# A change to a kernel

A Trainium2 kernel in Tile. Each change is traced through the code before it is run; then its result is given, and at the end why.

## The inputs

From the reference program:

~~~python
kernel_name = 'mk_prb_d2_jaxref_r8_89f004'
~~~

The reference program's inputs, by name, type and shape:

~~~text
L0_attn_x: float32 [2, 1024, 128]
L0_attn_bv_q: float32 [16, 8]
L0_attn_bv_k: float32 [16, 8]
L0_attn_bv_v: float32 [16, 8]
L0_ffn_gw: float32 [128, 32]
L0_ffn_gb: float32 [32]
L0_ffn_w1: float32 [32, 128, 64]
L0_ffn_b1: float32 [32, 64]
L0_ffn_w3: float32 [32, 128, 64]
L0_ffn_b3: float32 [32, 64]
L0_ffn_w2: float32 [32, 64, 128]
L0_ffn_b2: float32 [32, 128]
L0_ffn_sw1: float32 [128, 128]
L0_ffn_sb1: float32 [128]
L0_ffn_sw3: float32 [128, 128]
L0_ffn_sb3: float32 [128]
L0_ffn_sw2: float32 [128, 128]
L0_ffn_sb2: float32 [128]
L1_attn_pos_emb_k: float32 [256, 8]
L1_attn_Wq: float32 [128, 128]
L1_attn_Wk: float32 [128, 128]
L1_attn_Wv: float32 [128, 128]
L1_attn_Wproj: float32 [128, 128]
L1_ffn_gate_w: float32 [16, 128]
L1_ffn_gate_bias: float32 [16]
L1_ffn_gate_proj: float32 [16, 176, 128]
L1_ffn_up_proj: float32 [16, 176, 128]
L1_ffn_down_proj: float32 [16, 128, 176]
L1_ffn_shared_gate_w: float32 [352, 128]
L1_ffn_shared_up_w: float32 [352, 128]
L1_ffn_shared_down_w: float32 [128, 352]
~~~

## The kernel

This version passes the check below. Parts that the changes do not touch are left out, as marked.

~~~python
import math
from contextlib import ExitStack
import concourse.bass as bass
import concourse.tile as tile
from concourse import mybir
from concourse.masks import make_identity
from concourse._compat import with_exitstack
F32 = mybir.dt.float32
AF = mybir.ActivationFunctionType
ALU = mybir.AluOpType
AX = mybir.AxisListType
PSUM = bass.MemoryType.PSUM
DRAM = bass.MemoryType.DRAM
P = 128
D = 128
B = 2
T = 1024
NT = T // P
TB = 512
NB = T // TB
H = 16
HD = D // H
NS = 4
NG = 4
EPS = 1e-5
BIG = 3.0e38
E0, I0, K0, G0, KG0 = 32, 64, 4, 8, 4
E1, I1, K1, G1, KG1 = 16, 176, 4, 4, 2
M0 = E0 * I0 // P
M1 = E1 * I1 // P
SH1 = 2 * I1
W = 512
NEAR = 3 * P
RAD = 128
@with_exitstack
def fused_layers_kernel(ctx: ExitStack, tc: tile.TileContext, a: dict, out: bass.AP):
    nc = tc.nc
    const = ctx.enter_context(tc.tile_pool(name="const", bufs=1))
    moe_pool = tc.tile_pool(name="moe", bufs=2, side="right")
# ... lines 40 to 48 stand in the diff
    def big():
        return psum["big"].tile([P, 2, TB], F32, tag="big", name="big")
# ... lines 51 to 75 stand in the diff
    gw = load(l0, "gw", [P, E0])
    gb = load_row(l0, "gb", E0)
    w1 = load(l0, "w1", [P, E0 * I0])
    w3 = load(l0, "w3", [P, E0 * I0])
    b1 = load(l0, "b1", [P, M0])
    b3 = load(l0, "b3", [P, M0])
    w2 = load(l0, "w2", [P, M0, D], a["w2"].rearrange("(m p) d -> p m d", p=P))
    b2 = load(l0, "b2", [E0, D])
    sw1 = load(l0, "sw1", [P, D])
    sb1 = load(l0, "sb1", [P, 1])
    sw3 = load(l0, "sw3", [P, D])
# ... lines 87 to 106 stand in the diff
    ident = const.tile([P, P], F32, tag="ident", name="ident")
    make_identity(nc, ident)
    mask = const.tile([P, NS], F32, tag="mask", name="mask")
    nc.vector.tensor_reduce(
        mask, ident.rearrange("p (r s d) -> p s r d", r=NG, s=NS), AX.XY, ALU.add
    )
    def sign(src, name):
        pos_ = const.tile([P, 1], F32, tag=name + "p", name=name + "p")
        neg_ = const.tile([P, 1], F32, tag=name + "n", name=name + "n")
        sg = const.tile([P, 1], F32, tag=name + "s", name=name + "s")
        nc.vector.tensor_scalar(pos_, src, 0.0, None, ALU.is_gt)
        nc.vector.tensor_scalar(neg_, src, 0.0, None, ALU.is_lt)
        nc.vector.tensor_sub(sg, pos_, neg_)
        return sg
    sq, sk, sv = sign(bvq, "sq"), sign(bvk, "sk"), sign(bvv, "sv")
    sqk = const.tile([P, 1], F32, tag="sqk", name="sqk")
    nc.vector.tensor_mul(sqk, sq, sk)
    mqk = const.tile([P, NS], F32, tag="mqk", name="mqk")
    nc.vector.tensor_scalar(mqk, mask, sqk, None, ALU.mult)
    msv = const.tile([P, NS], F32, tag="msv", name="msv")
    nc.vector.tensor_scalar(msv, mask, sv, None, ALU.mult)
    posd = const.tile([P, 2 * RAD], F32, tag="posd", name="posd")
    lo_col, hi_col = pos[:, RAD:RAD + 1], pos[:, RAD - 1:RAD]
    nc.vector.tensor_scalar(posd[:, 0:RAD], pos[:, RAD:2 * RAD], lo_col, None, ALU.subtract)
    nc.vector.tensor_scalar(posd[:, RAD:2 * RAD], pos[:, 0:RAD], lo_col, None, ALU.subtract)
    aux = [(HD * s + HD) % 32 for s in range(NS)]
    is_aux = const.tile([P, NS], F32, tag="is_aux", name="is_aux")
    not_aux = const.tile([P, NS], F32, tag="not_aux", name="not_aux")
    pick = const.tile([P, D], F32, tag="pick", name="pick")
    for s in range(NS):
        rows = ident.rearrange("p (r c) -> p r c", r=NG)[:, :, aux[s]:aux[s] + 1]
        nc.vector.tensor_reduce(is_aux[:, s:s + 1], rows, AX.XY, ALU.add)
        nc.vector.tensor_copy(
            pick.rearrange("p (r s d) -> p r s d", r=NG, s=NS)[:, :, s, :],
            rows.to_broadcast([P, NG, HD]),
        )
    nc.vector.tensor_scalar(not_aux, is_aux, -1.0, 1.0, ALU.mult, ALU.add)
    k_add = const.tile([P, 2, NS], F32, tag="k_add", name="k_add")
    for i, col in enumerate((lo_col, hi_col)):
        nc.vector.tensor_scalar(k_add[:, i, :], not_aux, col, None, ALU.mult)
        nc.vector.tensor_add(k_add[:, i, :], k_add[:, i, :], is_aux)
    rev = const.tile([P, E0], F32, tag="rev", name="rev")
    nc.gpsimd.iota(rev, [[-1, E0]], base=E0, channel_multiplier=0,
                   allow_small_or_imprecise_dtypes=True)
    def layernorm(x, xn, pool):
        st = pool.tile([P, NT, 6], F32, tag="ln_st", name="ln_st")
        mv = pool.tile([P, NT, 2], F32, tag="ln_mv", name="ln_mv")
        for i in range(NT):
            nc.vector.bn_stats(st[:, i, :], x[:, i, :])
            nc.vector.bn_aggr(mv[:, i, :], st[:, i, :])
        var = pool.tile([P, NT], F32, tag="ln_var", name="ln_var")
        root = pool.tile([P, NT], F32, tag="ln_root", name="ln_root")
        t = pool.tile([P, NT], F32, tag="ln_t", name="ln_t")
        rstd = pool.tile([P, NT], F32, tag="ln_rstd", name="ln_rstd")
        nc.vector.tensor_scalar(var, mv[:, :, 1], EPS, None, ALU.add)
        nc.scalar.activation(root, var, AF.Sqrt)
        nc.vector.reciprocal(t, root)
        nc.vector.tensor_mul(t, t, var)
        nc.vector.tensor_add(t, t, root)
        nc.vector.tensor_scalar(t, t, 0.5, None, ALU.mult)
        nc.vector.reciprocal(rstd, t)
        for i in range(NT):
            nc.vector.tensor_scalar(
                xn[:, i * D:(i + 1) * D], x[:, i, :], mv[:, i, 0:1], rstd[:, i:i + 1],
                ALU.subtract, ALU.mult,
            )
    def transpose_tokens(xn, xT):
        for q in range(NB):
            ps = quads(small())
            for i in range(4):
                t = 4 * q + i
                nc.tensor.transpose(ps[:, i, :], xn[:, t * D:(t + 1) * D], ident)
            dst = quads(xT[:, q * TB:(q + 1) * TB])
            if q % 2:
                nc.scalar.copy(dst, ps)
            else:
                nc.vector.tensor_copy(dst, ps)
    def spread(col, n):
        return col.unsqueeze(2).to_broadcast([P, col.shape[1], n])
    def top_k(work, n_rows, n, k, pool, tag):
        picked = pool.tile([P, n_rows, n], F32, tag=tag + "p", name=tag + "p")
        best = pool.tile([P, n_rows], F32, tag=tag + "b", name=tag + "b")
# ... lines 189 to 197 stand in the diff
            else:
                one = pool.tile([P, n_rows, n], F32, tag=tag + "o", name=tag + "o")
            nc.vector.tensor_tensor(one, eq, spread(best, n), ALU.is_equal)
            if j:
                nc.vector.tensor_add(picked, picked, one)
            if j < k - 1:
                nc.vector.scalar_tensor_tensor(work, one, -BIG, work, ALU.mult, ALU.add)
        return picked
    def top_groups(sc, n, g, k, pool, tag):
        v = sc.rearrange("p t (g m) -> p (t g) m", g=g)
        names = ["hi", "lo", "hj", "lj"]
        t = {m: pool.tile([P, NT * g], F32, tag=tag + m, name=tag + m) for m in names}
        nc.vector.tensor_tensor(t["hi"], v[:, :, 0], v[:, :, 1], ALU.max)
# ... lines 211 to 223 stand in the diff
            nc.tensor.matmul(ps[:, i, :], xT[:, i * P:(i + 1) * P], w, start=True, stop=True)
        return ps
    def combine_weights_out(cw, n, pool, rows, b):
        cwT = pool.tile([n, T], F32, tag="cwT", name="cwT", bufs=2)
        for q in range(NB):
            ps = quads(small())
            for i in range(4):
                nc.tensor.transpose(ps[0:n, i, :], cw[:, 4 * q + i, :], ident)
            nc.vector.tensor_copy(quads(cwT[:, q * TB:(q + 1) * TB]), ps[0:n])
        nc.sync.dma_start(rows[:, b * T:(b + 1) * T], cwT)
        return cwT
    def keep_rows(eng, dst, y, rows, first):
        if first:
# ... lines 237 to 291 stand in the diff
        work = l0.tile([P, NT, E0], F32, tag="work", name="work")
        nc.vector.tensor_tensor(sc, ps, gb.unsqueeze(1).to_broadcast([P, NT, E0]), ALU.add)
        nc.vector.tensor_reduce(red, sc, AX.X, ALU.max)
        nc.vector.tensor_tensor(sc, sc, spread(red, E0), ALU.subtract)
        nc.scalar.activation(sc, sc, AF.Exp)
# ... lines 297 to 303 stand in the diff
        kw = keep.rearrange("p t g -> p (t g)").unsqueeze(2).to_broadcast(wide)
        dw = drop.rearrange("p t g -> p (t g)").unsqueeze(2).to_broadcast(wide)
# ... lines 306 to 382 stand in the diff
        while lo < end:
            e = lo // I1
            hi = min(end, (e + 1) * I1)
# ... lines 386 to 429 stand in the diff
    LEAD = 10
    full, head, near, qa, negmax, yacc, probs = {}, {}, {}, {}, {}, {}, {}
    attn = {}
    zeros = l1.tile([P, P - 1], F32, tag="zeros", name="zeros")
    nc.vector.memset(zeros, 0.0)
    N_BOUNCE = 10
    bounces = []
    for i in range(N_BOUNCE):
        t = dram.tile([NG, P, W], F32, tag=f"bounce{i}", name=f"bounce{i}")
        for r in range(NG):
            nc.sync.dma_start(t[r, :, 0:P - 1], zeros)
        bounces.append(t)
    for s in range(NS):
        for i in range(4):
            t = l1.tile([P, D], F32, tag=f"negmax{s}{i}", name=f"negmax{s}{i}")
            nc.gpsimd.memset(t, 0.0)
            negmax[s, i] = t
    def rows_of(r):
        return slice(32 * r, 32 * r + 32)
    def projections(b):
        qf = l1.tile([P, T], F32, tag="qf", name="qf")
        kf = l1.tile([P, T], F32, tag="kf", name="kf")
        v = l1.tile([P, NT, D], F32, tag="vf", name="vf")
        for q in range(NB):
            c = slice(q * TB, (q + 1) * TB)
            ps = small()
            nc.tensor.matmul(ps, wq, xT1[b][:, c], start=True, stop=True)
            nc.scalar.mul(qf[:, c], ps, 1.0 / math.sqrt(HD))
            ps = small()
            nc.tensor.matmul(ps, wk, xT1[b][:, c], start=True, stop=True)
            nc.vector.tensor_copy(kf[:, c], ps)
            ps = quads(small())
            for i in range(4):
                t = q * TB + i * P
                nc.tensor.matmul(ps[:, i, :], xT1[b][:, t:t + P], wv, start=True, stop=True)
            nc.scalar.copy(v[:, 4 * q:4 * q + 4, :], ps)
        full[b] = qf, kf, v
        attn[b] = [l1.tile([P, T], F32, tag=name, name=name) for name in ("attn1", "sums")]
    def operands(b, s):
        qf, kf, v = full[b]
        qs = l1.tile([P, T], F32, tag="qs", name="qs", bufs=2)
        nc.vector.tensor_scalar(qs, qf, mask[:, s:s + 1], None, ALU.mult)
        ks = []
        for i, name in enumerate(("kls", "khs")):
            t = l1.tile([P, T], F32, tag=name, name=name, bufs=2)
            nc.vector.tensor_scalar(t, kf, not_aux[:, s:s + 1], k_add[:, i, s:s + 1], ALU.mult, ALU.add)
            ks.append(t)
        vs = l1.tile([P, NT, D], F32, tag="vs", name="vs", bufs=2)
        nc.gpsimd.tensor_copy(vs, v)
        ones = vs.rearrange("p t (r c) -> p t r c", r=NG)[:, :, :, aux[s]:aux[s] + 1]
        nc.gpsimd.memset(ones, 1.0)
        head[b, s] = qs, ks[0], ks[1], vs
    n_rel = [0]
    def positions(n, pair):
        b, s, q = groups[n]
        qs = head[b, s][0]
        ps = [small().rearrange("p (j w) -> p j w", j=2) for _ in range(NG)]
        for j in range(2):
            t = q * TB + (2 * pair + j) * P
            for r in range(NG):
                g = rows_of(r)
                nc.tensor.matmul(ps[r][:, j, :], qs[g, t:t + P], posd[g, :], start=True, stop=True)
        rel = l1.tile([P, 2, NG, NEAR], F32, tag="rel", name="rel", bufs=2)
        for r in range(NG):
            nc.scalar.copy(rel[:, :, r, 0:2 * RAD], ps[r])
        for j in range(2):
            nc.gpsimd.tensor_copy(
                rel[:, j, :, 2 * RAD:NEAR],
                rel[:, j, :, 2 * RAD - 1:2 * RAD].to_broadcast([P, NG, NEAR - 2 * RAD]),
            )
        for j in range(2):
# ... lines 501 to 505 left out
            t = l1.tile([P, NG, NEAR], F32, tag="near", name="near", bufs=8)
            skew = bass.AP(bounce.tensor, bounce.offset + P - 1, [[W - 1, P], [P * W, NG], [1, NEAR]])
            nc.sync.dma_start(t, skew)
            near[n, 2 * pair + j] = t
    def spans(lo, hi, cut):
        c = min(max(lo, cut), hi)
        return [(lo, c, 0)] * (lo < c) + [(c, hi, 1)] * (c < hi)
    maxima = {}
    def scan(n, i, half):
        b, s, q = groups[n]
        qs, kl, kh, _ = head[b, s]
        qt = 4 * q + i
        ps = [small() for _ in range(NG)]
        lo, hi = 4 * half, 4 * half + 4
        for k0, k1, far in spans(lo, hi, qt + 2):
            for r in range(NG):
                g = rows_of(r)
                nc.tensor.matmul(
                    ps[r][:, (k0 - lo) * P:(k1 - lo) * P], qs[g, qt * P:(qt + 1) * P],
                    (kh if far else kl)[g, k0 * P:k1 * P], start=True, stop=True,
                )
        if half == 0:
            maxima[n, i] = l1.tile([P, NG, 4], F32, tag="maxima", name="maxima", bufs=3), []
        mx, used = maxima[n, i]
        n0, n1 = max(lo, qt - 1), min(hi, qt + 2)
        if n0 >= n1:
            pieces = [(lo, hi, False)]
        else:
            pieces = [(lo, n0, False)] * (lo < n0) + [(n0, n1, True)] + [(n1, hi, False)] * (n1 < hi)
        for k0, k1, close in pieces:
            slot = len(used)
            used.append(slot)
            for r in range(NG):
                part = ps[r][:, (k0 - lo) * P:(k1 - lo) * P]
                if close:
                    junk = l1.tile([P, NEAR], F32, tag="junk", name="junk")
                    w0 = (k0 - (qt - 1)) * P
                    nc.vector.tensor_tensor_reduce(
                        junk[:, 0:(k1 - k0) * P], part, near[n, i][:, r, w0:w0 + (k1 - k0) * P],
                        1.0, -BIG, ALU.add, ALU.max, mx[:, r, slot:slot + 1],
                    )
                else:
                    nc.vector.tensor_reduce(mx[:, r, slot:slot + 1], part, AX.X, ALU.max)
        if half == 1:
            out_ = negmax[s, i].rearrange("p (r c) -> p r c", r=NG)[:, :, aux[s]]
            nc.vector.tensor_reduce(out_, mx[:, :, 0:len(used)], AX.X, ALU.max, negate=True)
    def augment(n):
        b, s, q = groups[n]
        ps = small()
        for i in range(4):
            nc.tensor.matmul(
                ps[:, i * P:(i + 1) * P], negmax[s, i], ident, is_transpose=True, start=True, stop=True
            )
        t = l1.tile([P, TB], F32, tag="qa", name="qa", bufs=2)
        nc.vector.tensor_add(t, head[b, s][0][:, q * TB:(q + 1) * TB], ps)
        qa[n] = t
    def scores(n, kt):
        b, s, q = groups[n]
        _, kl, kh, _ = head[b, s]
        ps = [small() for _ in range(NG)]
        close = [i for i in range(4) if abs(4 * q + i - kt) <= 1]
        for r in range(NG):
            for i in close:
                w0 = (kt - (4 * q + i) + 1) * P
                nc.tensor.matmul(
                    ps[r][:, i * P:(i + 1) * P], near[n, i][:, r, w0:w0 + P], ident,
                    is_transpose=True, start=(i == close[0]), stop=False, skip_group_check=True,
                )
        cut = min(max(kt - 1 - 4 * q, 0), 4)
        parts = [(0, cut, kh)] * (cut > 0) + [(cut, 4, kl)] * (cut < 4)
        for m, (i0, i1, k) in enumerate(parts):
            for r in range(NG):
                g = rows_of(r)
                nc.tensor.matmul(
                    ps[r][:, i0 * P:i1 * P], k[g, kt * P:(kt + 1) * P], qa[n][g, i0 * P:i1 * P],
                    start=(m == 0 and not close), stop=(m == len(parts) - 1), skip_group_check=True,
                )
        p = l1.tile([P, NG, TB], F32, tag="p", name="p", bufs=2)
        for r in range(NG):
            nc.scalar.activation(p[:, r, :], ps[r], AF.Exp)
        probs[n, kt] = p
    def values(n, kt):
        b, s, q = groups[n]
        vs = head[b, s][3]
        if kt == 0:
            yacc[n] = acc()
        y = yacc[n]
        for r in range(NG):
            nc.tensor.matmul(
                y[rows_of(r), :], vs[:, kt, rows_of(r)], probs[n, kt][:, r, :],
                start=(kt == 0), stop=(kt == NT - 1),
            )
    def unload(n):
        b, s, q = groups[n]
        yu = l1.tile([P, TB], F32, tag="yu", name="yu")
        nc.scalar.copy(yu, yacc[n])
        for dst, rows in zip(attn[b], (mask, is_aux)):
            keep_rows(nc.vector, dst[:, q * TB:(q + 1) * TB], yu, rows[:, s:s + 1], s == 0)
    def finish(b, q):
        y, sums = attn[b]
        for i in range(4):
            c = slice(q * TB + i * P, q * TB + (i + 1) * P)
            ps = small()
            nc.tensor.matmul(ps[:, 0:P], pick, sums[:, c], start=True, stop=True)
            inv = l1.tile([P, P], F32, tag="inv", name="inv", bufs=2)
            nc.vector.reciprocal(inv, ps[:, 0:P])
            nc.vector.tensor_mul(y[:, c], y[:, c], inv)
    def project(b, q):
        y = attn[b][0]
        o = l1.tile([P, 4, D], F32, tag="o", name="o", bufs=2)
        ps = quads(small())
        for i in range(4):
            c = slice(q * TB + i * P, q * TB + (i + 1) * P)
            nc.tensor.matmul(ps[:, i, :], y[:, c], wp, start=True, stop=False)
            nc.tensor.matmul(ps[:, i, :], yT1[b][:, c], ident, start=False, stop=True)
        nc.vector.tensor_add(o, x2s[b][:, 4 * q:4 * q + 4, :], ps)
        nc.sync.dma_start(out[b, q * TB:(q + 1) * TB, :].rearrange("(i p) d -> p i d", p=P), o)
    begin = {}
    def at_step(t, f, *args):
        begin.setdefault(t, []).append((f, args))
    for n, (b, s, q) in enumerate(groups):
# ... lines 627 to 633 left out
    for n, (b, s, q) in enumerate(groups):
        for kt in range(NT):
            at_step(8 * n + kt, scores, n, kt)
# ... lines 637 to 639 left out
        for kt in range(NT):
            at_step(8 * n + kt + 1, values, n, kt)
        at_step(8 * n + NT + 1, unload, n)
        if s == NS - 1:
            at_step(8 * n + NT + 3, finish, b, q)
            at_step(8 * n + NT + 5, project, b, q)
    with tc.manual_schedule(engines={mybir.EngineType.PE}):
        for t in sorted(begin):
            for f, args in begin[t]:
                f(*args)
def kernel(**inputs):
    import numpy as np
    import concourse.bacc as bacc
    from concourse.bass_utils import run_bass_kernel_spmd
    g = {k: np.asarray(v) for k, v in inputs.items()}
    f0, f1 = "L0_ffn_", "L1_ffn_"
    laid = {
        "x": g["L0_attn_x"],
        "bv_q": g["L0_attn_bv_q"].reshape(D, 1),
        "bv_k": g["L0_attn_bv_k"].reshape(D, 1),
        "bv_v": g["L0_attn_bv_v"].reshape(D, 1),
        "gw": g[f0 + "gw"],
        "gb": g[f0 + "gb"],
        "w1": g[f0 + "w1"].transpose(1, 0, 2).reshape(D, E0 * I0),
        "b1": g[f0 + "b1"].reshape(M0, P).T,
        "w3": g[f0 + "w3"].transpose(1, 0, 2).reshape(D, E0 * I0),
        "b3": g[f0 + "b3"].reshape(M0, P).T,
        "w2": g[f0 + "w2"].reshape(E0 * I0, D),
        "b2": g[f0 + "b2"],
        "sw1": g[f0 + "sw1"],
        "sb1": g[f0 + "sb1"].reshape(P, 1),
        "sw3": g[f0 + "sw3"],
        "sb3": g[f0 + "sb3"].reshape(P, 1),
        "sw2": g[f0 + "sw2"],
        "sb2": g[f0 + "sb2"].reshape(P, 1),
        "posT": g["L1_attn_pos_emb_k"].T,
        "wq": g["L1_attn_Wq"].T,
        "wk": g["L1_attn_Wk"].T,
        "wv": g["L1_attn_Wv"].T,
        "wp": g["L1_attn_Wproj"].T,
        "gate_w": g[f1 + "gate_w"].T,
        "gate_b": g[f1 + "gate_bias"],
        "gproj": g[f1 + "gate_proj"].reshape(E1 * I1, D).T,
        "uproj": g[f1 + "up_proj"].reshape(E1 * I1, D).T,
        "dproj": g[f1 + "down_proj"].transpose(0, 2, 1).reshape(E1 * I1, D),
        "sgw": g[f1 + "shared_gate_w"].T,
        "suw": g[f1 + "shared_up_w"].T,
        "sdw": g[f1 + "shared_down_w"].T,
    }
    nc = bacc.Bacc("TRN2", target_bir_lowering=False, num_devices=1)
    arrays, args = {}, {}
    for name, v in laid.items():
        v = np.ascontiguousarray(v)
        arrays[f"in_{name}_dram"] = v
        args[name] = nc.dram_tensor(
            f"in_{name}_dram", v.shape, mybir.dt.from_np(v.dtype), kind="ExternalInput"
        ).ap()
    out = nc.dram_tensor("out_0_dram", (B, T, D), F32, kind="ExternalOutput").ap()
# ... lines 698 to 701 left out
~~~

## The check

Each version is built for the chip and then run in the instruction-level simulator with its race detector on. The run must end, and the outputs must be finite and agree with the reference within bounds. A version can fail by a data race, a semaphore race, a deadlock, NaN or inf, wrong values, a read of memory that it has not written, or a refusal by the build. The simulator fills memory that was never written with NaN and refuses most reads of bytes that still belong to an earlier tile. Tile gives a tile its slot at its first write; tiles of one tag take their slots in the order in which the code first writes them, while other ready work may be reordered; a deadlock over slots is found when the kernel is built.

## Change 1, to the kernel above

~~~diff
--- before.py
+++ after.py
@@ -40,9 +40,9 @@
     moe = moe_pool.__enter__()
     dram = ctx.enter_context(tc.tile_pool(name="dram", bufs=1, space=DRAM))
     psum = {}
-    def psum_pools(n_big, n_acc, n_sm):
+    def psum_pools(n_big, n_acc, n_ffn, n_sm):
         held = ExitStack()
-        for name, n in (("big", n_big), ("acc", n_acc), ("sm", n_sm)):
+        for name, n in (("big", n_big), ("acc", n_acc), ("ffn", n_ffn), ("sm", n_sm)):
             if n:
                 psum[name] = held.enter_context(tc.tile_pool(name=f"ps_{name}{n_sm}", bufs=n, space=PSUM))
         return held
@@ -51,25 +51,25 @@
     def acc():
         return psum["acc"].tile([P, TB], F32, tag="acc", name="acc")
     def small():
+        if "sm" not in psum:
+            return big()[:, 0, :]
         return psum["sm"].tile([P, TB], F32, tag="sm", name="sm")
     def quads(t):
         return t.rearrange("p (i c) -> p i c", c=P)
-    banks = psum_pools(3, 1, 1)
+    banks = psum_pools(3, 1, 1, 0)
     w1_pool = tc.tile_pool(name="w1pool", bufs=1, side="right")
     l1w = w1_pool.__enter__()
     l0_pool = tc.tile_pool(name="l0", bufs=1)
     l0 = l0_pool.__enter__()
-    xs = []
-    for b in range(B):
-        xb = l0.tile([P, NT, D], F32, tag=f"x{b}", name=f"x{b}")
-        nc.sync.dma_start(xb, a["x"][b].rearrange("(i p) d -> p i d", p=P))
-        xs.append(xb)
-    def load(pool, name, shape, src=None, eng=None):
+    def load(pool, name, shape, src=None):
         t = pool.tile(shape, F32, tag=name, name=name)
-        (eng or nc.scalar).dma_start(t, a[name] if src is None else src)
+        nc.sync.dma_start(t, a[name] if src is None else src)
         return t
     def load_row(pool, name, n):
         return load(pool, name, [P, n], a[name].partition_broadcast(P))
+    xs = [l0.tile([P, NT, D], F32, tag=f"x{b}", name=f"x{b}") for b in range(B)]
+    for b in range(B):
+        nc.sync.dma_start(xs[b], a["x"][b].rearrange("(i p) d -> p i d", p=P))
     bvq = load(const, "bv_q", [P, 1])
     bvk = load(const, "bv_k", [P, 1])
     bvv = load(const, "bv_v", [P, 1])
@@ -87,20 +87,20 @@
     sb3 = load(l0, "sb3", [P, 1])
     sw2 = load(l0, "sw2", [P, D])
     sb2 = load(l0, "sb2", [P, 1])
-    wq = load(const, "wq", [P, D], eng=nc.sync)
-    wk = load(const, "wk", [P, D], eng=nc.sync)
-    wv = load(const, "wv", [P, D], eng=nc.sync)
-    wp = load(const, "wp", [P, D], eng=nc.sync)
-    gate_w = load(l1w, "gate_w", [P, E1], eng=nc.sync)
-    gate_b = load(l1w, "gate_b", [P, E1], a["gate_b"].partition_broadcast(P), eng=nc.sync)
-    gproj = load(l1w, "gproj", [P, E1 * I1], eng=nc.sync)
-    uproj = load(l1w, "uproj", [P, E1 * I1], eng=nc.sync)
-    dproj = load(l1w, "dproj", [P, M1, D], a["dproj"].rearrange("(m p) d -> p m d", p=P), eng=nc.sync)
-    sgw = load(l1w, "sgw", [P, SH1], eng=nc.sync)
-    suw = load(l1w, "suw", [P, SH1], eng=nc.sync)
+    gate_w = load(l1w, "gate_w", [P, E1])
+    gate_b = load_row(l1w, "gate_b", E1)
+    gproj = load(l1w, "gproj", [P, E1 * I1])
+    uproj = load(l1w, "uproj", [P, E1 * I1])
+    dproj = load(l1w, "dproj", [P, M1, D], a["dproj"].rearrange("(m p) d -> p m d", p=P))
+    sgw = load(l1w, "sgw", [P, SH1])
+    suw = load(l1w, "suw", [P, SH1])
     sdw = l1w.tile([P, 3, D], F32, tag="sdw", name="sdw")
     nc.sync.dma_start(sdw[:, 0:2, :], a["sdw"][0:256, :].rearrange("(m p) d -> p m d", p=P))
     nc.sync.dma_start(sdw[0:SH1 - 256, 2, :], a["sdw"][256:SH1, :])
+    wq = load(const, "wq", [P, D])
+    wk = load(const, "wk", [P, D])
+    wv = load(const, "wv", [P, D])
+    wp = load(const, "wp", [P, D])
     pos = const.tile([P, 2 * RAD], F32, tag="pos", name="pos")
     for m in range(H):
         nc.sync.dma_start(pos[m * HD:(m + 1) * HD, :], a["posT"])
@@ -189,9 +189,11 @@
         eq = pool.tile([P, n_rows, n], F32, tag=tag + "e", name=tag + "e")
         order = rev[:, E0 - n:E0].unsqueeze(1).to_broadcast([P, n_rows, n])
         for j in range(k):
+            yield
             nc.vector.tensor_reduce(best, work, AX.X, ALU.max)
             nc.vector.tensor_tensor(eq, work, spread(best, n), ALU.is_equal)
             nc.vector.tensor_tensor(eq, eq, order, ALU.mult)
+            yield
             nc.vector.tensor_reduce(best, eq, AX.X, ALU.max)
             if j == 0:
                 one = picked
@@ -211,13 +213,14 @@
         nc.vector.tensor_tensor(t["lo"], v[:, :, 0], v[:, :, 1], ALU.min)
         nc.vector.tensor_tensor(t["hj"], v[:, :, 2], v[:, :, 3], ALU.max)
         nc.vector.tensor_tensor(t["lj"], v[:, :, 2], v[:, :, 3], ALU.min)
+        yield
         nc.vector.tensor_tensor(t["lo"], t["lo"], t["lj"], ALU.max)
         nc.vector.tensor_tensor(t["lj"], t["hi"], t["hj"], ALU.min)
         nc.vector.tensor_tensor(t["lo"], t["lo"], t["lj"], ALU.max)
         nc.vector.tensor_tensor(t["hi"], t["hi"], t["hj"], ALU.max)
         gs = pool.tile([P, NT, g], F32, tag=tag + "gs", name=tag + "gs")
         nc.vector.tensor_add(gs.rearrange("p t g -> p (t g)"), t["hi"], t["lo"])
-        return top_k(gs, NT, g, k, pool, tag + "k")
+        return (yield from top_k(gs, NT, g, k, pool, tag + "k"))
     def gate_logits(xT, w, n):
         ps = small()[:, 0:NT * n].rearrange("p (t n) -> p t n", n=n)
         for i in range(NT):
@@ -237,55 +240,60 @@
             eng.tensor_scalar(dst, y, rows, None, ALU.mult)
         else:
             eng.scalar_tensor_tensor(dst, y, rows, dst, ALU.mult, ALU.add)
-    def ffn_block(units, xT, tok, yT, bias_mm, out_bias, add=None):
-        y = acc()
-        n = len(units)
-        held = []
-        def close(i):
-            m, h, w2m = held[i]
-            nc.tensor.matmul(y, w2m, h[0:m], start=(i == 0), stop=(i == n - 1 and bias_mm is None))
-        for i, (m, wa, wb, w2m, ba, bb, rows) in enumerate(units):
-            if rows is not None:
-                cb = moe.tile([P, TB], F32, tag="cb", name="cb", bufs=3)
-                for lo, hi, src in rows:
-                    nc.sync.dma_start(cb[lo:hi, :], src[tok:tok + TB].partition_broadcast(hi - lo))
-            hh = big()
-            nc.tensor.matmul(hh[0:m, 0, :], wa, xT, start=True, stop=True)
-            nc.tensor.matmul(hh[0:m, 1, :], wb, xT, start=True, stop=True)
-            if i:
-                close(i - 1)
-            sg = moe.tile([P, TB], F32, tag="sg", name="sg")
-            t = moe.tile([P, TB], F32, tag="t", name="t")
-            h = moe.tile([P, TB], F32, tag="h", name="h", bufs=3)
-            if ba is None:
-                nc.scalar.activation(sg[0:m], hh[0:m, 0, :], AF.Sigmoid)
-                nc.vector.tensor_mul(t[0:m], hh[0:m, 0, :], sg[0:m])
-                nc.vector.tensor_mul(h[0:m], hh[0:m, 1, :], t[0:m])
+    units, opened, closed = [], [], [0]
+    def ffn_block(parts, xT, tok, yT, bias_mm, out_bias):
+        held = {}
+        for i, part in enumerate(parts):
+            units.append((part, xT, tok, held, i == 0, i == len(parts) - 1, yT, bias_mm, out_bias))
+    def open_unit():
+        (m, wa, wb, w2m, ba, bb, rows), xT, tok = units[len(opened)][:3]
+        if rows is not None:
+            cb = moe.tile([P, TB], F32, tag="cb", name="cb", bufs=4)
+            for lo, hi, src in rows:
+                nc.sync.dma_start(cb[lo:hi, :], src[tok:tok + TB].partition_broadcast(hi - lo))
+        hh = big()
+        nc.tensor.matmul(hh[0:m, 0, :], wa, xT, start=True, stop=True)
+        nc.tensor.matmul(hh[0:m, 1, :], wb, xT, start=True, stop=True)
+        sg = moe.tile([P, TB], F32, tag="sg", name="sg")
+        t = moe.tile([P, TB], F32, tag="t", name="t")
+        h = moe.tile([P, TB], F32, tag="h", name="h", bufs=4)
+        if ba is None:
+            nc.scalar.activation(sg[0:m], hh[0:m, 0, :], AF.Sigmoid)
+            nc.vector.tensor_mul(t[0:m], hh[0:m, 0, :], sg[0:m])
+            nc.vector.tensor_mul(h[0:m], hh[0:m, 1, :], t[0:m])
+        else:
+            nc.scalar.activation(sg[0:m], hh[0:m, 0, :], AF.Sigmoid, bias=ba)
+            nc.vector.scalar_tensor_tensor(t[0:m], hh[0:m, 0, :], ba, sg[0:m], ALU.add, ALU.mult)
+            nc.vector.scalar_tensor_tensor(h[0:m], hh[0:m, 1, :], bb, t[0:m], ALU.add, ALU.mult)
+        if rows is not None:
+            nc.gpsimd.tensor_mul(h[0:m], h[0:m], cb[0:m])
+        opened.append(h)
+    def close_unit():
+        (m, _, _, w2m, _, _, _), _, _, held, first, last, yT, bias_mm, out_bias = units[closed[0]]
+        h = opened[closed[0]]
+        opened[closed[0]] = None
+        closed[0] += 1
+        if first:
+            held["y"] = psum["ffn"].tile([P, TB], F32, tag="ffn", name="ffn")
+        y = held["y"]
+        nc.tensor.matmul(y, w2m, h[0:m], start=first, stop=last and bias_mm is None)
+        if last:
+            if bias_mm is not None:
+                nc.tensor.matmul(y, bias_mm[0], bias_mm[1], start=False, stop=True)
+            if out_bias is not None:
+                nc.vector.tensor_scalar(yT, y, out_bias, None, ALU.add)
             else:
-                nc.scalar.activation(sg[0:m], hh[0:m, 0, :], AF.Sigmoid, bias=ba)
-                nc.vector.scalar_tensor_tensor(t[0:m], hh[0:m, 0, :], ba, sg[0:m], ALU.add, ALU.mult)
-                nc.vector.scalar_tensor_tensor(h[0:m], hh[0:m, 1, :], bb, t[0:m], ALU.add, ALU.mult)
-            if rows is not None:
-                nc.gpsimd.tensor_mul(h[0:m], h[0:m], cb[0:m])
-            held.append((m, h, w2m))
-        close(n - 1)
-        if bias_mm is not None:
-            nc.tensor.matmul(y, bias_mm[0], bias_mm[1], start=False, stop=True)
-        if out_bias is not None:
-            nc.vector.scalar_tensor_tensor(yT, y, out_bias, add, ALU.add, ALU.add)
-        else:
-            nc.scalar.copy(yT, y)
+                nc.scalar.copy(yT, y)
     cw0_rows = dram.tile([E0, B * T], F32, tag="cw0", name="cw0")
     cw1_rows = dram.tile([E1, B * T], F32, tag="cw1", name="cw1")
-    xn0, xT0, cwT0 = [], [], []
-    for b in range(B):
-        xn = l0.tile([P, T], F32, tag=f"xn{b}", name=f"xn{b}")
-        xT = l0.tile([P, T], F32, tag=f"xT{b}", name=f"xT{b}")
-        layernorm(xs[b], xn, l0)
-        transpose_tokens(xn, xT)
-        xn0.append(xn)
-        xT0.append(xT)
-    for b in range(B):
+    xn0, xT0, cwT0 = {}, {}, {}
+    def normed0(b):
+        xn0[b] = l0.tile([P, T], F32, tag=f"xn{b}", name=f"xn{b}")
+        layernorm(xs[b], xn0[b], l0)
+    def turned0(b):
+        xT0[b] = l0.tile([P, T], F32, tag=f"xT{b}", name=f"xT{b}")
+        transpose_tokens(xn0[b], xT0[b])
+    def gate0(b):
         ps = gate_logits(xT0[b], gw, E0)
         sc = l0.tile([P, NT, E0], F32, tag="sc", name="sc")
         red = l0.tile([P, NT], F32, tag="red", name="red")
@@ -297,7 +305,7 @@
         nc.vector.tensor_reduce(red, sc, AX.X, ALU.add)
         nc.vector.reciprocal(red, red)
         nc.vector.tensor_tensor(sc, sc, spread(red, E0), ALU.mult)
-        keep = top_groups(sc, E0, G0, KG0, l0, "g0")
+        keep = yield from top_groups(sc, E0, G0, KG0, l0, "g0")
         drop = l0.tile([P, NT, G0], F32, tag="drop", name="drop")
         nc.vector.tensor_scalar(drop, keep, -1.0, BIG, ALU.add, ALU.mult)
         wide = [P, NT * G0, E0 // G0]
@@ -306,77 +314,79 @@
         w4 = work.rearrange("p t (g m) -> p (t g) m", g=G0)
         nc.vector.tensor_tensor(w4, sc.rearrange("p t (g m) -> p (t g) m", g=G0), kw, ALU.mult)
         nc.vector.tensor_tensor(w4, w4, dw, ALU.add)
-        picked = top_k(work, NT, E0, K0, l0, "e0")
+        picked = yield from top_k(work, NT, E0, K0, l0, "e0")
         nc.vector.tensor_mul(picked, picked, sc)
-        cwT0.append(combine_weights_out(picked, E0, l0, cw0_rows, b))
-    units0 = [
-        (P, w1[:, m * P:(m + 1) * P], w3[:, m * P:(m + 1) * P], w2[:, m, :], b1[:, m:m + 1], b3[:, m:m + 1],
-         [(0, I0, cw0_rows[2 * m]), (I0, P, cw0_rows[2 * m + 1])])
-        for m in range(M0)
-    ] + [(P, sw1, sw3, sw2, sb1, sb3, None)]
-    def sigmoid_attention(b, attn):
-        pending = None
-        for s in range(NS):
-            qm = l0.tile([P, T], F32, tag="qm", name="qm", bufs=2)
-            nc.vector.tensor_scalar(qm, xT0[b], mqk[:, s:s + 1], None, ALU.mult)
-            for q in range(NB):
-                y = acc()
-                last = 4 * (q + 1) - 1
-                for kt in range(last + 1):
-                    off = max(0, kt * P - q * TB)
-                    halves = [big(), big()]
-                    for r in (2, 3, 0, 1):
-                        g = slice(32 * r, 32 * r + 32)
-                        nc.tensor.matmul(
-                            halves[r // 2][:, r % 2, off:TB], xT0[b][g, kt * P:(kt + 1) * P],
-                            qm[g, q * TB + off:(q + 1) * TB], start=True, stop=True,
-                        )
-                    at = l0.tile([P, NG, TB], F32, tag="at", name="at", bufs=3)
-                    for i, sc in enumerate(halves):
-                        nc.scalar.activation(
-                            at[:, 2 * i:2 * i + 2, off:TB], sc[:, :, off:TB], AF.Sigmoid,
-                            scale=4.0 / math.sqrt(HD),
-                        )
-                    if kt * P >= q * TB:
-                        nc.gpsimd.affine_select(
-                            out=at[:, :, off:off + P], in_=at[:, :, off:off + P],
-                            pattern=[[0, NG], [1, P]], compare_op=ALU.is_ge, fill=0.0, base=0,
-                            channel_multiplier=-1,
-                        )
-                    def rest(y=y, at=at, kt=kt, off=off, last=last, s=s, q=q):
-                        for r in range(NG):
-                            nc.tensor.matmul(
-                                y[32 * r:32 * r + 32, off:TB],
-                                xn0[b][:, kt * P + 32 * r:kt * P + 32 * r + 32],
-                                at[:, r, off:TB], start=(kt == 0), stop=(kt == last),
-                            )
-                        if kt == last:
-                            keep_rows(nc.vector, attn[:, q * TB:(q + 1) * TB], y, msv[:, s:s + 1], s == 0)
-                    if pending:
-                        pending()
-                    pending = rest
-        pending()
-    x2s, xT1 = [], []
-    for b in range(B):
-        attn = l0.tile([P, T], F32, tag="attn", name="attn", bufs=2)
-        sigmoid_attention(b, attn)
-        x2 = const.tile([P, NT, D], F32, tag=f"x2{b}", name=f"x2{b}")
+        yield
+        cwT0[b] = combine_weights_out(picked, E0, l0, cw0_rows, b)
+    def blocks0(b):
+        parts = [
+            (P, w1[:, m * P:(m + 1) * P], w3[:, m * P:(m + 1) * P], w2[:, m, :], b1[:, m:m + 1],
+             b3[:, m:m + 1], [(0, I0, cw0_rows[2 * m]), (I0, P, cw0_rows[2 * m + 1])])
+            for m in range(M0)
+        ] + [(P, sw1, sw3, sw2, sb1, sb3, None)]
         for q in range(NB):
-            yT = moe.tile([P, TB], F32, tag="yT", name="yT")
-            ffn_block(units0, xT0[b][:, q * TB:(q + 1) * TB], b * T + q * TB, yT,
-                      (b2, cwT0[b][:, q * TB:(q + 1) * TB]), sb2, attn[:, q * TB:(q + 1) * TB])
+            yT0[b, q] = moe.tile([P, TB], F32, tag="yT", name="yT")
+            ffn_block(parts, xT0[b][:, q * TB:(q + 1) * TB], b * T + q * TB, yT0[b, q],
+                      (b2, cwT0[b][:, q * TB:(q + 1) * TB]), sb2)
+    attn0, yT0, masked, y_of, at_of = {}, {}, {}, {}, {}
+    steps0 = [(b, s, q, kt) for b in range(B) for s in range(NS) for q in range(NB)
+              for kt in range(4 * (q + 1))]
+    def scores0(i):
+        b, s, q, kt = steps0[i]
+        if kt == q == 0:
+            masked[b, s] = l0.tile([P, T], F32, tag="qm", name="qm", bufs=2)
+            nc.vector.tensor_scalar(masked[b, s], xT0[b], mqk[:, s:s + 1], None, ALU.mult)
+            if s == 0:
+                attn0[b] = l0.tile([P, T], F32, tag="attn", name="attn", bufs=2)
+        off = max(0, kt * P - q * TB)
+        halves = [big(), big()]
+        for r in (2, 3, 0, 1):
+            g = slice(32 * r, 32 * r + 32)
+            nc.tensor.matmul(
+                halves[r // 2][:, r % 2, off:TB], xT0[b][g, kt * P:(kt + 1) * P],
+                masked[b, s][g, q * TB + off:(q + 1) * TB], start=True, stop=True,
+            )
+        at = l0.tile([P, NG, TB], F32, tag="at", name="at", bufs=2)
+        for j, sc in enumerate(halves):
+            nc.scalar.activation(
+                at[:, 2 * j:2 * j + 2, off:TB], sc[:, :, off:TB], AF.Sigmoid, scale=4.0 / math.sqrt(HD)
+            )
+        if kt * P >= q * TB:
+            nc.gpsimd.affine_select(
+                out=at[:, :, off:off + P], in_=at[:, :, off:off + P], pattern=[[0, NG], [1, P]],
+                compare_op=ALU.is_ge, fill=0.0, base=0, channel_multiplier=-1,
+            )
+        at_of[i] = at
+    def values0(i):
+        b, s, q, kt = steps0[i]
+        off = max(0, kt * P - q * TB)
+        last = 4 * (q + 1) - 1
+        if kt == 0:
+            y_of[b, s, q] = acc()
+        y, at = y_of[b, s, q], at_of.pop(i)
+        for r in range(NG):
+            nc.tensor.matmul(
+                y[32 * r:32 * r + 32, off:TB], xn0[b][:, kt * P + 32 * r:kt * P + 32 * r + 32],
+                at[:, r, off:TB], start=(kt == 0), stop=(kt == last),
+            )
+        if kt == last:
+            keep_rows(nc.vector, attn0[b][:, q * TB:(q + 1) * TB], y, msv[:, s:s + 1], s == 0)
+    x2s, xT1, xn1 = {}, {}, {}
+    def added0(b):
+        for q in range(NB):
+            nc.gpsimd.tensor_add(yT0[b, q], yT0[b, q], attn0[b][:, q * TB:(q + 1) * TB])
+    def merged0(b):
+        x2s[b] = const.tile([P, NT, D], F32, tag=f"x2{b}", name=f"x2{b}")
+        for q in range(NB):
             ps = quads(small())
             for i in range(4):
-                nc.tensor.transpose(ps[:, i, :], yT[:, i * P:(i + 1) * P], ident)
-            nc.vector.tensor_add(x2[:, 4 * q:4 * q + 4, :], xs[b][:, 4 * q:4 * q + 4, :], ps)
-        xn = l0.tile([P, T], F32, tag="xn1", name="xn1")
-        xT = const.tile([P, T], F32, tag=f"xT1{b}", name=f"xT1{b}")
-        layernorm(x2, xn, l0)
-        transpose_tokens(xn, xT)
-        x2s.append(x2)
-        xT1.append(xT)
-    l0_pool.__exit__(None, None, None)
-    mid = ctx.enter_context(tc.tile_pool(name="mid", bufs=1))
+                nc.tensor.transpose(ps[:, i, :], yT0[b, q][:, i * P:(i + 1) * P], ident)
+            nc.vector.tensor_add(x2s[b][:, 4 * q:4 * q + 4, :], xs[b][:, 4 * q:4 * q + 4, :], ps)
+        xn1[b] = l0.tile([P, T], F32, tag=f"xn{b}", name="xn1")
+        layernorm(x2s[b], xn1[b], l0)
+    def turned1(b):
+        xT1[b] = const.tile([P, T], F32, tag=f"xT1{b}", name=f"xT1{b}")
+        transpose_tokens(xn1[b], xT1[b])
     def rows1(m):
         lo, end = m * P, (m + 1) * P
         got = []
@@ -386,44 +396,107 @@
             got.append((lo - m * P, hi - m * P, cw1_rows[e]))
             lo = hi
         return got
-    units1 = [
-        (P, gproj[:, m * P:(m + 1) * P], uproj[:, m * P:(m + 1) * P], dproj[:, m, :], None, None, rows1(m))
-        for m in range(M1)
-    ]
-    for m in range(3):
-        n = min(P, SH1 - m * P)
-        units1.append((n, sgw[:, m * P:m * P + n], suw[:, m * P:m * P + n], sdw[0:n, m, :], None, None, None))
-    yT1 = []
-    with tc.tile_pool(name="gate1", bufs=1) as g1:
-        for b in range(B):
-            ps = gate_logits(xT1[b], gate_w, E1)
-            sc = g1.tile([P, NT, E1], F32, tag="sc", name="sc1")
-            sf = g1.tile([P, NT, E1], F32, tag="sf", name="sf1")
-            red = g1.tile([P, NT], F32, tag="red", name="red1")
-            nc.scalar.activation(sc, ps, AF.Sigmoid)
-            nc.vector.tensor_tensor(sf, sc, gate_b.unsqueeze(1).to_broadcast([P, NT, E1]), ALU.add)
-            keep = top_groups(sf, E1, G1, KG1, g1, "g1")
-            wide = [P, NT * G1, E1 // G1]
-            kw = keep.rearrange("p t g -> p (t g)").unsqueeze(2).to_broadcast(wide)
-            s4 = sf.rearrange("p t (g m) -> p (t g) m", g=G1)
-            nc.vector.tensor_tensor(s4, s4, kw, ALU.mult)
-            picked = top_k(sf, NT, E1, K1, g1, "e1")
-            nc.vector.tensor_mul(picked, picked, sc)
-            nc.vector.tensor_reduce(red, picked, AX.X, ALU.add)
-            nc.vector.tensor_scalar(red, red, 1e-20, None, ALU.add)
-            nc.vector.reciprocal(red, red)
-            nc.vector.tensor_tensor(picked, picked, spread(red, E1), ALU.mult)
-            combine_weights_out(picked, E1, g1, cw1_rows, b)
-        for b in range(B):
-            yTb = mid.tile([P, T], F32, tag=f"yT1{b}", name=f"yT1{b}")
-            for q in range(NB):
-                ffn_block(units1, xT1[b][:, q * TB:(q + 1) * TB], b * T + q * TB,
-                          yTb[:, q * TB:(q + 1) * TB], None, None)
-            yT1.append(yTb)
+    def gate1(b):
+        ps = gate_logits(xT1[b], gate_w, E1)
+        sc = l1w.tile([P, NT, E1], F32, tag="sc", name="sc1")
+        sf = l1w.tile([P, NT, E1], F32, tag="sf", name="sf1")
+        red = l1w.tile([P, NT], F32, tag="red", name="red1")
+        nc.scalar.activation(sc, ps, AF.Sigmoid)
+        nc.vector.tensor_tensor(sf, sc, gate_b.unsqueeze(1).to_broadcast([P, NT, E1]), ALU.add)
+        keep = yield from top_groups(sf, E1, G1, KG1, l1w, "g1")
+        wide = [P, NT * G1, E1 // G1]
+        kw = keep.rearrange("p t g -> p (t g)").unsqueeze(2).to_broadcast(wide)
+        s4 = sf.rearrange("p t (g m) -> p (t g) m", g=G1)
+        nc.vector.tensor_tensor(s4, s4, kw, ALU.mult)
+        picked = yield from top_k(sf, NT, E1, K1, l1w, "e1")
+        nc.vector.tensor_mul(picked, picked, sc)
+        nc.vector.tensor_reduce(red, picked, AX.X, ALU.add)
+        nc.vector.tensor_scalar(red, red, 1e-20, None, ALU.add)
+        nc.vector.reciprocal(red, red)
+        nc.vector.tensor_tensor(picked, picked, spread(red, E1), ALU.mult)
+        yield
+        combine_weights_out(picked, E1, l1w, cw1_rows, b)
+    yT1 = [const.tile([P, T], F32, tag=f"yT1{b}", name=f"yT1{b}") for b in range(B)]
+    def blocks1(b):
+        parts = [
+            (P, gproj[:, m * P:(m + 1) * P], uproj[:, m * P:(m + 1) * P], dproj[:, m, :], None, None,
+             rows1(m)) for m in range(M1)
+        ]
+        for m in range(3):
+            n = min(P, SH1 - m * P)
+            parts.append((n, sgw[:, m * P:m * P + n], suw[:, m * P:m * P + n], sdw[0:n, m, :], None, None, None))
+        for q in range(NB):
+            ffn_block(parts, xT1[b][:, q * TB:(q + 1) * TB], b * T + q * TB,
+                      yT1[b][:, q * TB:(q + 1) * TB], None, None)
+    gates = {}
+    def begin_gate(key, gen):
+        gates[key] = gen
+        next(gen)
+    def go_on(key, last=False):
+        for _ in gates[key]:
+            if not last:
+                return
+    N_ATT, U0, HALF = len(steps0), 16, NB * (M0 + 1)
+    N_PARTS0, N_PARTS1 = 15, 15
+    extra = {}
+    def at(c, f, *args):
+        extra.setdefault(c, []).append((f, args))
+    at(0, normed0, 0)
+    at(0, turned0, 0)
+    at(0, begin_gate, (0, 0), gate0(0))
+    at(0, normed0, 1)
+    for i in range(N_PARTS0):
+        at(0, go_on, (0, 0))
+    at(4, turned0, 1)
+    at(6, begin_gate, (0, 1), gate0(1))
+    for i in range(N_PARTS0):
+        at(6, go_on, (0, 1))
+    at(14, go_on, (0, 0), True)
+    at(U0, blocks0, 0)
+    at(28, go_on, (0, 1), True)
+    at(28, blocks0, 1)
+    m0 = U0 + HALF + 3
+    at(m0, added0, 0)
+    at(m0 + 1, merged0, 0)
+    at(m0 + 5, turned1, 0)
+    at(m0 + 6, begin_gate, (1, 0), gate1(0))
+    for i in range(N_PARTS1):
+        at(m0 + 7 + i, go_on, (1, 0))
+    at(m0 + 9 + N_PARTS1, go_on, (1, 0), True)
+    at(N_ATT, blocks1, 0)
+    at(N_ATT + 2, added0, 1)
+    at(N_ATT + 4, merged0, 1)
+    at(N_ATT + 10, turned1, 1)
+    at(N_ATT + 11, begin_gate, (1, 1), gate1(1))
+    for i in range(N_PARTS1):
+        at(N_ATT + 12 + i, go_on, (1, 1))
+    at(N_ATT + 16 + N_PARTS1, go_on, (1, 1), True)
+    at(N_ATT + 18 + N_PARTS1, blocks1, 1)
+    with tc.manual_schedule(engines={mybir.EngineType.PE}):
+        c = 0
+        while c < N_ATT or closed[0] < len(units):
+            for f, args in extra.get(c, ()):
+                f(*args)
+            if c < N_ATT:
+                scores0(c)
+                due = max(0, c - U0 + 1)
+                if due > HALF:
+                    due = HALF + (due - HALF) * HALF // (N_ATT - U0 - HALF)
+            else:
+                due = len(units)
+            fresh = len(opened) < due
+            if fresh:
+                open_unit()
+            if 0 < c <= N_ATT:
+                values0(c - 1)
+            if closed[0] < len(opened) - 2 or (not fresh and c >= N_ATT):
+                close_unit()
+            c += 1
+    l0_pool.__exit__(None, None, None)
     w1_pool.__exit__(None, None, None)
     moe_pool.__exit__(None, None, None)
     banks.close()
-    banks = psum_pools(0, 1, 7)
+    banks = psum_pools(0, 1, 0, 7)
     ctx.callback(banks.close)
     l1 = ctx.enter_context(tc.tile_pool(name="l1", bufs=1))
     groups = [(b, s, q) for b in range(B) for s in range(NS) for q in range(NB)]
~~~

### Trace

1. Hunks in order.
- PSUM: new pool `ffn`; first phase `psum_pools(3, 1, 1, 0)`; `small()` falls back to `big()[:, 0, :]`.
- Loads: all on `nc.sync`, `wq..wp` moved later.
- `top_k`, `top_groups`, `gate0` and `gate1` become generators.
- `ffn_block` only queues units; `open_unit` and `close_unit` emit them; `cb` and `h` get bufs 4; the `add` operand goes.
- Layer 0 is split into `normed0`, `turned0`, `scores0`, `values0`, `added0` and `merged0`; `at` gets bufs 2; `xn1` takes tag `xn{b}`.
- Layer 1 gate tiles move to `l1w`, `yT1` to `const`; `l0` stays open through layer 1's FFN.
- A step loop under `manual_schedule` for PE; attention phase `psum_pools(0, 1, 0, 7)`.

2. PSUM banks. First phase: `big` 3×2, `acc` 1, `ffn` 1, total 8. Second phase: 1+7 = 8. `"sm" not in psum` is true in the first phase and false after the second call, where `small()` returns `sm` tiles. The budget fits.

3. Constants. M0 = 16, M1 = 22. N_ATT = 2·4·(4+8) = 96. HALF = 2·17 = 34, U0 = 16, m0 = 53. Units: 0–33 for batch 0, 34–67 for batch 1, then 50 per `blocks1`, 68–117 and 118–167.

4. Generator counts. `gate0` yields 1 + 2·4 + 2·4 + 1 = 18 times; `begin_gate` plus 15 calls consume 16, and `go_on(..., True)` runs the rest. It does so at c=14 for batch 0, before `blocks0(0)` reads `cwT0[0]` at c=16, and at c=28 for batch 1, listed before `blocks0, 1`. `gate1` yields 1 + 4 + 8 + 1 = 14 times; surplus `go_on` calls find an exhausted generator and do nothing. Gate (1,0) finishes at c=73, gate (1,1) at c=121.

5. Do the two layer-0 gates overlap on one-slot tags? Gate (0,0) runs 16 yields at c=0: one in `top_groups`, 8 in `g0k`, 7 in `e0` (j=0a, 0b, 1a, 1b, 2a, 2b, 3a). It stops at the top of j=3. Its `sc`, `work`, `e0p`, `e0b` and `e0e` tiles are live until c=14. At c=6 gate (0,1) allocates `sc = l0.tile(..., tag="sc")` in the bufs=1 pool and writes it with `nc.vector.tensor_tensor(sc, ps, gb...)`. That write needs batch 0's `sc` released, whose last reader is `nc.vector.tensor_mul(picked, picked, sc)`, traced at c=14.

6. Can batch 0's tail run first? Only PE is fixed in program order; VectorE work may be reordered. The tail's VectorE operations use batch 0's `best`, `eq`, `work`, `picked` and `sc`, already holding slots, plus a new tile `one` of tag `e0o` at j=3. None of them needs PE before `combine_weights_out`, so `sc` alone could be freed out of trace order.

7. The tag `e0o` decides it. First writes in code order: batch 0 j=1 and j=2 at c=0; batch 1 j=1 and j=2 at c=6 (gate (0,1) also runs 16 yields, and the j=1 and j=2 `one` writes follow yields 1b and 2b); batch 0 j=3 at c=14. The line is `one = pool.tile([P, n_rows, n], F32, tag=tag + "o", ...)` in the `else` branch, taken for every j > 0. Tiles of one tag are first written in code order, so batch 0's j=3 `one` follows batch 1's j=1 and j=2 `one`.

8. Close the cycle.
- Batch 1's `tensor_tensor(one, eq, spread(best, n), ALU.is_equal)` reads batch 1's `eq` and `best`.
- These need the single `e0e` and `e0b` slots.
- Batch 0's `eq` and `best` have as last reader batch 0's j=3 `tensor_tensor(one, eq, ...)`.
- That instruction is the first write of the j=3 `one`, which waits behind batch 1's `one` writes by step 7.

A second path runs through `sc`: batch 1's `work` needs batch 1's `sc`, which needs `tensor_mul(picked, picked, sc)` of batch 0, which needs `tensor_add(picked, picked, one)` at j=3. No reordering breaks either loop. This is a deadlock over slots, found when the kernel is built.

9. PE side of the same stall. `gate_logits` at c=6 takes a `big` tile whose only reader is batch 1's first `sc` write. That slot is never freed, two `big` slots remain for `scores0`, and the transposes at c=14 wait on `picked` of batch 0 with all later PE work behind them.

10. Unit pacing, briefly. At c=16 due=1; at c=49 due=34. After that due = 34 + (c−49)·34//46: c=50 gives 34, c=95 gives 68. Opens: 68 by c=95, never beyond `len(units)` = 68. Closes lag by two: unit 33 opens at c=49 and closes when `len(opened)` reaches 36, due=36 at c=52. `added0(0)` at c=53 follows it, and attention for batch 0 ended with `values0(47)` at c=48. Unit 67 closes at c=97, after opens 68 and 69; `added0(1)` at c=98 is in order.

11. Layer 1 pacing. Units 68–117 open at c=96..145; `blocks1(1)` is queued at c=129, after `cw1_rows` for batch 1 is written at c=121. The loop stays alive through all `extra` entries. At the end `not fresh` closes the last two units. `h` has at most three live tiles against 4 slots.

12. Tag `yT`, two slots. Batch 0's tiles are written at closes 16 and 33 and released by `merged0(0)` at c=54. Batch 1's first write is close 50, when `len(opened)` reaches 53, near c=75. The slots are free by then.

13. Tag `xn{b}` reuse. `xn0[0]` is last read by `values0(47)` at c=48 and `xn1[0]` is written at c=54; `xn0[1]` is last read at c=96 and `xn1[1]` written at c=100. Both are in order. Layer 1's gates do not overlap (59–73, 107–121). `added0` on GpSimd touches SBUF only.

14. SBUF. `l0`, `l1w`, `moe` and `const` already overlapped. Growth: `yT1` +8 KiB in `const`, gate tiles about 4 KiB plus `cwT` 8 KiB in `l1w`, `cb` and `h` +4 KiB. Savings: `at` −8 KiB, `xn1` −4 KiB. A rough sum gives `l0` about 98 KiB, `l1w` 50, `moe` 28, `const` 30: near 206 KiB against about 208 KiB usable per the Trainium skill, "SBUF — State Buffer". In bytes, the large items: `l0` x 8192, w1/w3/w2 24576, shared 2048, xn 8192, xT 8192, qm 8192, at 16384, attn 8192, cwT 8192, gate tiles about 8500, total about 100700; `l1w` 33792+2816+1536+8192+about 4500 = 50800; `moe` 28672; `const` 24576+2048+about 3800 = 30400. Sum about 210600 against about 212800: it fits narrowly, so a space refusal is possible but not shown.

15. Weighing. The cycle of steps 7–8 holds on every schedule, rests on printed lines and is met at build time. A space refusal is only possible. The forecast is a deadlock over slots between gate (0,0) and gate (0,1).

Verdict before the run: it deadlocks (chance of passing: 10 in 100).

### Result

The version deadlocked.

~~~text
DeadlockException: Deadlock detected!
Tile sc_506 (needed by I-509, InstTensorTensor from kernel.py::301) is waiting for a slot of tag 'sc' (without tag= or offset=, a tile's tag is its name) of pool 'l0' (bufs=1); all of that tag's slots are held by sc_277.
Tile qm_1339 (needed by I-1340, InstTensorScalarPtr from kernel.py::338) is waiting for a slot of tag 'qm' (without tag= or offset=, a tile's tag is its name) of pool 'l0' (bufs=2); all of that tag's slots are held by qm_673, qm_978.
If the tiles on a line above must be live at the same time, raise bufs= for their tag or give some of them another tag.
  line 771, in kernel: with tile.TileContext(nc) as tc:
~~~

## Trying a fix

Steps 5 to 8 found this: `sc_506` waits on `sc_277` in the one-slot tag `sc`; the `qm_1339` line follows from the stall. `N_PARTS0` must let the first gate reach its 18th yield, 17 calls after `begin_gate`, before the second gate starts; extra slots would need tight SBUF.

~~~diff
--- before.py
+++ after.py
@@ -438,5 +438,5 @@
                 return
     N_ATT, U0, HALF = len(steps0), 16, NB * (M0 + 1)
-    N_PARTS0, N_PARTS1 = 15, 15
+    N_PARTS0, N_PARTS1 = 17, 15
     extra = {}
     def at(c, f, *args):
~~~

All of the first gate's VectorE work, its last `e0o` write and the product with `sc` included, is now written before the second gate. Only its transposes stay at step 14; the second gate's `e0p` waits for them, and nothing on TensorE before step 14 needs that tile. No tile or slot is added, so space is unchanged. The narrow total of trace step 14 or a later slot cycle could still appear, but the count of 18 makes a pass likely. Chance of passing: 88 in 100.

The patched version passed the check.

The pass confirms that writing the first gate's last selection round and its product with `sc` before the second gate starts cures the fault, though the patched version was not run on a chip. The try says too much with "All of the first gate's VectorE work" and "Only its transposes stay at step 14": `combine_weights_out` also has the `nc.vector.tensor_copy` into `cwT` and the DMA to `rows`, and they stay at loop step 14 with the transposes. It keeps the generators, but the last selection round is no longer held back, for batch 0 until loop step 14 and for batch 1 until loop step 28. The word "must" is too strong for "`N_PARTS0` must let the first gate reach its 18th yield": placing `at(14, go_on, (0, 0), True)` ahead of the second gate's `begin_gate`, at loop step 6 or earlier, is another place to mend, which was not run.

## Why change 1 failed

The check's notes give the deciding rule: tiles of one tag are first written in the order in which the code writes them. A paused gate whose next write of tag `e0o` stands after the second gate's writes of that tag cannot be finished first by reordering ready VectorE work. Before the change, `top_k` and `top_groups` had no `yield`, and the loop over `b` traced each gate whole before the next.

On a chip. The build stops while the instructions are being ordered, so no program exists and nothing reaches a chip.

The trace in hindsight. Steps 5, 7 and 8 decided it; the message shows the `sc` wait, which belongs to the second path of step 8. Step 14's space doubt rested on rough sums with left-out tiles; the patched version, which changes only a count of generator calls and no tile's shape, tag or bufs, shows that the space fits.

To carry over. When a generator that holds tiles is paused and a second instance starts on the same tags, count the yields consumed and look for a cycle: a first write that the first instance still has to make stands behind the second instance's first write of the same tag, while that write waits, directly or through its inputs, for a slot that the first instance frees only after its own. One cure is to trace such a write before the second instance's; others are to give it another tag, or to see that the second instance does not need the held slot.
